# Earlier input loads beside the table build, and a new place for the score matmuls in the last attention pair

A Trainium2 kernel in raw Bass, reviewed for correctness before it was run.

## The reference

~~~python
import numpy as np
import jax
import jax.numpy as jnp
def _softmax(x, axis=-1):
    return jax.nn.softmax(x, axis=axis)
def _gelu(x):
    return jax.nn.gelu(x, approximate=True)
def _silu(x):
    return jax.nn.silu(x)
def _sigmoid(x):
    return jax.nn.sigmoid(x)
def _layernorm(x, axis=-1, eps=1e-05):
    m = jnp.mean(x, axis=axis, keepdims=True)
    v = jnp.var(x, axis=axis, keepdims=True)
    return (x - m) / jnp.sqrt(v + eps)
def _scatter_add(tgt, idx, src, axis=0):
    return tgt.at[idx].add(src)
def _segment_sum(src, seg, n):
    return jax.ops.segment_sum(src, seg, n)
kernel_name = 'mk_vit_tower_cls_d1_tok_img4096_r4_7762e8'
def setup_inputs(seed: int=0):
    np.random.seed(seed)
    _w = jnp.asarray
    def _rec_inputs():
        import jax
        import jax.numpy as jnp
        _rk = jax.random.key(seed)
        x = -0.0064186 + 0.999588 * jax.random.normal(jax.random.fold_in(_rk, 1), (32, 128, 64, 2), jnp.float32)
        cls_tok = 0.02 * jax.random.normal(jax.random.fold_in(_rk, 5), (1, 1, 1024), jnp.float32)
        return (x, cls_tok)
    x, cls_tok = _rec_inputs()
    def _L0_tok_setup():
        import jax, jax.numpy as jnp
        import numpy as np
        import math
        H, N, C, L_VAL = (128, 64, 1, 1024)
        EPS = 1e-07
        def _reciprocal(x, epsilon):
            xc = jnp.conj(x)
            return xc / (x * xc + epsilon)
        key = jax.random.key(seed)
        k1, k2, k3 = jax.random.split(key, 3)
        log_dt = math.log(0.001) + jax.random.uniform(k1, (H,), dtype=jnp.float32) * (math.log(0.1) - math.log(0.001))
        log_dt = jnp.tile(log_dt[:, None], (1, 2))
        lam_im = jax.random.normal(k2, (N,), dtype=jnp.float32)
        Lambda = jnp.stack([-0.5 * jnp.ones((N,), jnp.float32), lam_im], axis=-1)
        W = jax.random.normal(k3, (C, H, N, 2), dtype=jnp.float32)
        return {'log_dt': log_dt, 'Lambda': Lambda, 'W': W, 'L': L_VAL}
    _L0_tok_all = _L0_tok_setup()
    _L0_tok_in = {k: v for k, v in _L0_tok_all.items() if k in ('log_dt', 'Lambda')}
    del _L0_tok_all
    def _L0_attn_setup():
        import jax, jax.numpy as jnp
        import numpy as np
        import math
        HIDDEN = 1024
        N_HEADS = 32
        N_KV_HEADS = 8
        HEAD_DIM = HIDDEN // N_HEADS
        GROUPS = N_HEADS // N_KV_HEADS
        ROPE_THETA = 10000.0
        TOKEN_BUDGET = 128
        INIT_BUDGET = 128
        RECENT_BUDGET = 128
        CHUNK = 16
        B, S = (1, 512)
        def _rotate_half(x):
            x1, x2 = jnp.split(x, 2, axis=-1)
            return jnp.concatenate([-x2, x1], axis=-1)
        def _rope(seq_len, dtype):
            inv_freq = 1.0 / ROPE_THETA ** (jnp.arange(0, HEAD_DIM, 2, dtype=jnp.float32) / HEAD_DIM)
            freqs = jnp.arange(seq_len, dtype=jnp.float32)[:, None] * inv_freq[None, :]
            emb = jnp.concatenate([freqs, freqs], axis=-1)
            return (jnp.cos(emb).astype(dtype), jnp.sin(emb).astype(dtype))
        key = jax.random.key(seed)
        ks = jax.random.split(key, 5)
        sc = 0.02
        return {'hidden_states': jax.random.normal(ks[0], (B, S, HIDDEN), dtype=jnp.float32), 'wq': jax.random.normal(ks[1], (N_HEADS * HEAD_DIM, HIDDEN), dtype=jnp.float32) * sc, 'wk': jax.random.normal(ks[2], (N_KV_HEADS * HEAD_DIM, HIDDEN), dtype=jnp.float32) * sc, 'wv': jax.random.normal(ks[3], (N_KV_HEADS * HEAD_DIM, HIDDEN), dtype=jnp.float32) * sc, 'wo': jax.random.normal(ks[4], (HIDDEN, N_HEADS * HEAD_DIM), dtype=jnp.float32) * sc}
    _L0_attn_all = _L0_attn_setup()
    _L0_attn_in = {k: v for k, v in _L0_attn_all.items() if k in ('wq', 'wk', 'wv', 'wo')}
    del _L0_attn_all
    def _L0_ffn_setup():
        import jax, jax.numpy as jnp
        import numpy as np
        K, OUT, IN = (4, 1024, 1024)
        key = jax.random.key(seed)
        k1, k2, k3 = jax.random.split(key, 3)
        x = jax.random.normal(k1, (4, 512, IN), dtype=jnp.float32)
        bits = jax.random.randint(k2, (K, OUT, IN), 0, 2)
        bases = (2 * bits - 1).astype(jnp.int8)
        alphas = jax.random.uniform(k3, (K, OUT, 1), dtype=jnp.float32)
        return {'x': x, 'bases': bases, 'alphas': alphas}
    _L0_ffn_all = _L0_ffn_setup()
    _L0_ffn_in = {k: v for k, v in _L0_ffn_all.items() if k in ('bases', 'alphas')}
    del _L0_ffn_all
    return {'x': x, 'cls_tok': cls_tok, 'L0_tok_log_dt': _L0_tok_in['log_dt'], 'L0_tok_Lambda': _L0_tok_in['Lambda'], 'L0_attn_wq': _L0_attn_in['wq'], 'L0_attn_wk': _L0_attn_in['wk'], 'L0_attn_wv': _L0_attn_in['wv'], 'L0_attn_wo': _L0_attn_in['wo'], 'L0_ffn_bases': _L0_ffn_in['bases'], 'L0_ffn_alphas': _L0_ffn_in['alphas']}
def reference(x, cls_tok, L0_tok_log_dt, L0_tok_Lambda, L0_attn_wq, L0_attn_wk, L0_attn_wv, L0_attn_wo, L0_ffn_bases, L0_ffn_alphas):
    import jax
    import jax.numpy as jnp
    def _L0_tok_ref(log_dt, Lambda, W, L):
        import jax, jax.numpy as jnp
        import numpy as np
        import math
        H, N, C, L_VAL = (128, 64, 1, 1024)
        EPS = 1e-07
        def _reciprocal(x, epsilon):
            xc = jnp.conj(x)
            return xc / (x * xc + epsilon)
        Lam = Lambda[:, 0] + 1j * Lambda[:, 1]
        Wc = W[..., 0] + 1j * W[..., 1]
        dt = jnp.exp(log_dt)
        dt_Lambda = dt[:, None, 0] * Lambda[None, :, 0] + 1j * (dt[:, None, 1] * Lambda[None, :, 1])
        pos = jnp.arange(L, dtype=jnp.float32)
        gt0 = (Lam.real > 0).astype(dt_Lambda.real.dtype)
        P_max = jax.lax.stop_gradient(dt_Lambda * (gt0 * (L - 1)))
        dt_Lambda_neg = dt_Lambda * (1 - 2 * gt0)
        num = jnp.exp(dt_Lambda_neg) - 1
        den = jnp.exp(dt_Lambda_neg * L) - 1
        Wc = Wc * num * _reciprocal(den * Lam, EPS)
        P = dt_Lambda[..., None] * pos - P_max[..., None]
        K = jnp.einsum('chn,hnl->chl', Wc, jnp.exp(P))
        return K.real.astype(jnp.float32)
    def _L0_attn_ref(hidden_states, wq, wk, wv, wo):
        import jax, jax.numpy as jnp
        import numpy as np
        import math
        HIDDEN = 1024
        N_HEADS = 32
        N_KV_HEADS = 8
        HEAD_DIM = HIDDEN // N_HEADS
        GROUPS = N_HEADS // N_KV_HEADS
        ROPE_THETA = 10000.0
        TOKEN_BUDGET = 128
        INIT_BUDGET = 128
        RECENT_BUDGET = 128
        CHUNK = 16
        B, S = (1, 512)
        def _rotate_half(x):
            x1, x2 = jnp.split(x, 2, axis=-1)
            return jnp.concatenate([-x2, x1], axis=-1)
        def _rope(seq_len, dtype):
            inv_freq = 1.0 / ROPE_THETA ** (jnp.arange(0, HEAD_DIM, 2, dtype=jnp.float32) / HEAD_DIM)
            freqs = jnp.arange(seq_len, dtype=jnp.float32)[:, None] * inv_freq[None, :]
            emb = jnp.concatenate([freqs, freqs], axis=-1)
            return (jnp.cos(emb).astype(dtype), jnp.sin(emb).astype(dtype))
        b, s, _ = hidden_states.shape
        dtype = hidden_states.dtype
        NEG = jnp.finfo(dtype).min
        q = (hidden_states @ wq.T).reshape(b, s, N_HEADS, HEAD_DIM).transpose(0, 2, 1, 3)
        k = (hidden_states @ wk.T).reshape(b, s, N_KV_HEADS, HEAD_DIM).transpose(0, 2, 1, 3)
        v = (hidden_states @ wv.T).reshape(b, s, N_KV_HEADS, HEAD_DIM).transpose(0, 2, 1, 3)
        cos, sin = _rope(s, dtype)
        q = q * cos[None, None] + _rotate_half(q) * sin[None, None]
        k = k * cos[None, None] + _rotate_half(k) * sin[None, None]
        k = jnp.repeat(k, GROUPS, axis=1)
        v = jnp.repeat(v, GROUPS, axis=1)
        scores = jnp.einsum('bhqd,bhkd->bhqk', q, k) / math.sqrt(HEAD_DIM)
        q_pos = jnp.arange(s)[:, None]
        k_pos = jnp.arange(s)[None, :]
        causal = k_pos <= q_pos
        masked = jnp.where(causal[None, None], scores, NEG)
        pad = -s % CHUNK
        padded = jnp.pad(masked, ((0, 0), (0, 0), (0, 0), (0, pad)), constant_values=NEG)
        n_chunks = (s + pad) // CHUNK
        chunk_max = padded.reshape(b, N_HEADS, s, n_chunks, CHUNK).max(axis=-1)
        k_top = min(max(3, TOKEN_BUDGET // CHUNK), n_chunks)
        _, topk_idx = jax.lax.top_k(chunk_max, k_top)
        chunk_mask = jnp.any(topk_idx[..., None] == jnp.arange(n_chunks), axis=-2)
        tok_mask = jnp.repeat(chunk_mask, CHUNK, axis=-1)[..., :s]
        init_mask = k_pos < INIT_BUDGET
        recent_mask = k_pos > q_pos - RECENT_BUDGET
        allowed = causal[None, None] & (tok_mask | init_mask[None, None] | recent_mask[None, None])
        final = jnp.where(allowed, scores, NEG)
        attn = jax.nn.softmax(final, axis=-1)
        out = jnp.einsum('bhqk,bhkd->bhqd', attn, v)
        out = out.transpose(0, 2, 1, 3).reshape(b, s, N_HEADS * HEAD_DIM)
        return out @ wo.T
    def _L0_ffn_ref(x, bases, alphas):
        import jax, jax.numpy as jnp
        import numpy as np
        K, OUT, IN = (4, 1024, 1024)
        W_q = jnp.sum(alphas * bases.astype(x.dtype), axis=0)
        return jnp.einsum('bsi,oi->bso', x, W_q)
    h = _L0_tok_ref(L0_tok_log_dt, L0_tok_Lambda, x, 1024)
    h = jnp.concatenate([jnp.broadcast_to(cls_tok, (h.shape[0], 1, h.shape[2])), h], axis=1)
    h = h + _L0_attn_ref(_layernorm(h, axis=-1), L0_attn_wq, L0_attn_wk, L0_attn_wv, L0_attn_wo)
    h = h + _L0_ffn_ref(_layernorm(h, axis=-1), L0_ffn_bases, L0_ffn_alphas)
    return h
_drawn_inputs = setup_inputs
def setup_inputs(seed=0):
    import zlib
    import numpy as np
    out = dict(_drawn_inputs(seed))
    spreads = {}
    factors = {}
    for name, (base, spread) in spreads.items():
        noise = np.random.default_rng([zlib.crc32(name.encode()), seed]).standard_normal(out[name].shape)
        drawn = base * np.exp(spread * noise) if base else spread * noise
        out[name] = jnp.asarray(drawn.astype(out[name].dtype))
    for name, factor in factors.items():
        out[name] = (out[name] * factor).astype(out[name].dtype)
    return out
~~~

## The kernel before

This version passed the check below.

Parts that the change does not touch are left out, as marked.

~~~python
import math
from contextlib import ExitStack
import numpy as np
import concourse.bass as bass
from concourse import mybir
F32 = mybir.dt.float32
F32R = mybir.dt.float32r
BF16 = mybir.dt.bfloat16
I8 = mybir.dt.int8
ALU = mybir.AluOpType
ACT = mybir.ActivationFunctionType
AX = mybir.AxisListType
P = 128
NB = 32
T = 128
D = 1024
NS = 64
IC = D // P
HD = 32
GROUPS = 4
KVW = 256
QKV = D + 2 * KVW
NA, NBT = 4, 256
NC, ND = 16, 16
EPS_TOK = 1e-7
EPS_LN = 1e-5
TWO_PI = 2.0 * math.pi
MAGIC = 1.5 * 2.0**23
TURN = 6.283185
NEG = -1.0e30
def host_constants():
    half = np.arange(P) // NS
    c = {}
    e = np.concatenate([ND * np.arange(NC), np.arange(ND), NBT * np.arange(NA)])
    c["exps"] = np.tile(e.astype(np.float32), (P, 1))
    top = [0.25, 0, 0.25, 0.5, 0.25, 0, -1]
    bot = [0, 0.25, -0.25, 0.5, 0.25, 0, 1]
    c["shifts"] = np.array([top if x == 0 else bot for x in half], np.float32)
    c["ident"] = np.eye(P, dtype=np.float32)
    q, k = np.arange(T)[:, None], np.arange(T)[None, :]
    c["mask"] = np.where(k <= q, 0.0, NEG).astype(np.float32)
    inv = 1.0 / 10000.0 ** (np.arange(0, HD, 2, dtype=np.float32) / HD)
    f = np.arange(T + 1, dtype=np.float32)[:, None] * inv[None, :].astype(np.float32)
    emb = np.concatenate([f, f], axis=-1)[1:]
    cos, sin = np.cos(emb).T, np.sin(emb).T
    sin = np.concatenate([-sin[: HD // 2], sin[HD // 2:]])
    c["rope"] = np.concatenate([np.tile(cos, (4, 1)), np.tile(sin, (4, 1))], axis=1).astype(np.float32)
    return c
def need(engine, semaphore, value):
    if not (isinstance(value, int) and value <= 0):
        engine.wait_ge(semaphore, value)
def hold(engine, passed):
    engine.sem_inc(passed, 1)
def position_tables(nc, mem, io):
    OB = D // P
    NK = 4
    NP = 3
    with ExitStack() as ctx:
        sb = lambda n, s, d=F32: ctx.enter_context(nc.sbuf_tensor(n, s, d))
        sem = lambda n: ctx.enter_context(nc.semaphore(n))
        H = P
# ... lines 62 to 81 left out
        F = sb("F", [P, 2, H])
        identf = sb("t_ident", [P, P])
        identb = sb("t_identb", [P, P], BF16)
        alpha = [sb(f"alpha{i}", [P, OB * NK]) for i in range(NP)]
        alpha_part = sb("alpha_part", [P, OB * NK, NP], BF16)
        base8 = [sb(f"base8_{i}", [P, NK, D], I8) for i in range(2)]
        base16 = [sb(f"base16_{i}", [P, NK, D], BF16) for i in range(2)]
# ... lines 89 to 92 left out
        pW = [ctx.enter_context(nc.psum_tensor(f"t_pW{i}", [P, IC // 2, P], F32)) for i in range(4)]
# ... lines 94 to 120 left out
        spans = [(segs["Ar"][0], segs["end"][0]), (segs["D1"][0], segs["Ar"][0]), (0, segs["D1"][0])]
        outer_of = lambda v, e0, ne: (v.unsqueeze(2).broadcast_to([P, H, ne]),
                                      eshift[:, e0:e0 + ne].unsqueeze(1).broadcast_to([P, H, ne]))
        grid = lambda v, ne: v.rearrange("p (h e) -> p h e", e=ne)
        @block.sync
        def _(sp):
            sp.dma_start(logdt[:], io["log_dt"].partition_broadcast(P)).then_inc(loaded, 16)
            for half in range(2):
                sp.dma_start(lam[NS * half:NS * half + NS, :], io["Lambda"]).then_inc(loaded, 16)
            sp.dma_start(exps[:], io["exps"]).then_inc(loaded, 16)
            sp.dma_start(shifts[:], io["shifts"]).then_inc(loaded, 16)
            sp.dma_start(alpha[0][:], io["alphas"]).then_inc(alpha_loaded, 16)
            sp.dma_start(identf[:], io["ident"]).then_inc(alpha_loaded, 16)
            def load_wo(n):
                need(sp, wo_low, n - 1)
                sp.dma_start(wo_in[n % 2][:], io["wo"][:, n, :]).then_inc(wo_loaded[n % 2], 16)
            for n in range(2):
                sp.dma_start(base8[n][:], io["bases"][:, n]).then_inc(base_loaded[n], 16)
            for n in range(2):
                load_wo(n)
            def store_parts(n):
                for q in range(2):
                    sp.wait_ge(wf_low, 2 * n + q + 1)
                    for k, name in enumerate(("wfh", "wfl")):
                        dst = io[name][:, 4 * q:4 * q + 4, n * P:(n + 1) * P]
                        sp.dma_start(dst, wf_parts[q][k][:].bitcast(F32)).then_inc(wf_stored[q], 16)
            for n in range(OB):
                if n + 2 >= OB:
                    half = slice(NS * (n % 2), NS * (n % 2) + NS)
                    other = slice(NS * (1 - n % 2), NS * (1 - n % 2) + NS)
                    sp.dma_start(mem["w1"][half], io["W"][half]).then_inc(mem["w_loaded"], 16)
                    sp.dma_start(mem["w2"][half], io["W"][other]).then_inc(mem["w_loaded"], 16)
                sp.wait_ge(wo_low, n + 1)
                for k, name in enumerate(("woh", "wol")):
                    sp.dma_start(io[name][:, n, :], wo_parts[n % 2][k][:].bitcast(F32)).then_inc(wo_stored[n % 2], 16)
                if n + 2 < OB:
                    load_wo(n + 2)
                store_parts(n)
            for i in range(2):
                sp.wait_ge(wo_stored[i], 16 * OB)
                sp.wait_ge(wf_stored[i], 32 * OB)
        @block.tensor
        def _(pe):
            def step(n, i, u):
                pe.wait_ge(cast, n + 1)
                pe.wait_ge(diag_ready, n + 1)
                for q in range(2):
                    need(pe, wf_low, 2 * n + q - 3)
                    for c in range(IC // 2):
                        col = (IC // 2 * q + c) * P
                        for k in range(NK):
                            for part in range(NP):
                                last = nc.tensor.matmul(pW[2 * u + q][:, c, :], base16[u][:, k, col:col + P],
                                                        diag[u][:, NP * k + part, :],
                                                        start=(k + part == 0), stop=(k == NK - 1 and part == NP - 1))
                    last.then_inc(wf_ready, 1)
            for u in range(2):
                step(u, 0, u)
            with pe.Fori(1, OB // 2) as i:
                for u in range(2):
                    step(2 * i + u, i, u)
        @block.gpsimd
        def _(pool):
            n = [0]
            def link(ins):
                n[0] += 1
                ins.then_inc(pool_chain, 1)
                pool.wait_ge(pool_chain, n[0])
            G_ = nc.gpsimd
# ... lines 190 to 195 left out
            def diagonal(b):
                need(pool, wf_ready, 2 * (b - 1))
                v = alpha_part[:, NK * b:NK * (b + 1), :].rearrange("p k r -> p (k r)")
                nc.gpsimd.tensor_tensor(diag[b % 2][:], identb[:].unsqueeze(1).broadcast_to([P, NK * NP, P]),
# ... lines 200 to 209 left out
            last.then_inc(mag_in, 1)
            for b in range(2, OB):
                wo_lower(b - 2)
                diagonal(b)
            for c in range(OB - 2, OB):
                wo_lower(c)
        @block.scalar
        def _(act):
            act.wait_ge(loaded, 80)
            nc.scalar.activation(dt[:], logdt[:], ACT.Exp).then_inc(dt_ready, 1)
            def cast_base(b):
                act.wait_ge(base_loaded[b % 2], 16 * (b // 2 + 1))
                need(act, wf_ready, 2 * (b - 1))
                nc.scalar.activation(base16[b % 2][:], base8[b % 2][:], ACT.Copy).then_inc(cast, 1)
            def load_base(b):
# ... lines 225 to 243 left out
            nc.scalar.activation(em[:], z[:, :, 0, :], ACT.Tanh, scale=0.5).then_inc(tanh_ready, 1)
            for b in range(OB):
                wf_upper(b)
                if b + 2 < OB:
                    cast_base(b + 2)
                if b == 0:
                    act.wait_ge(mag_in, 1)
                    nc.scalar.activation(mag[:], mag[:], ACT.Exp).then_inc(mag_ready, 1)
                if b < 3:
                    lo, hi = spans[b]
                    act.wait_ge(phase_ready, b + 1)
                    nc.scalar.activation(trig[:, lo:hi], trig[:, lo:hi], ACT.Sin, scale=TURN).then_inc(sin_ready, 1)
                if b + 1 < OB:
                    wo_upper(b + 1)
                if b + 4 < OB:
                    load_base(b + 4)
        @block.vector
        def _(dve):
# ... lines 262 to 266 left out
            V = nc.vector
# ... lines 268 to 273 left out
            dve.wait_ge(loaded, 80)
            link(V.tensor_scalar(g[:, 0:1], lam[:, 0:1], 0.0, None, ALU.is_gt))
            V.tensor_scalar(g[:, 1:2], g[:, 0:1], -float(NBT - 1), None, ALU.mult)
            V.tensor_scalar(g[:, 2:3], g[:, 0:1], -float(NBT * (NA - 1)), None, ALU.mult)
            link(V.tensor_scalar(g[:, 3:4], g[:, 0:1], -2.0, 1.0, ALU.mult, ALU.add))
            V.tensor_scalar(eshift[:, 0:NC], exps[:, 0:NC], g[:, 1:2], None, ALU.add)
            V.tensor_copy(eshift[:, NC:NC + ND], exps[:, NC:NC + ND])
            link(V.tensor_scalar(eshift[:, NC + ND:], exps[:, NC + ND:], g[:, 2:3], None, ALU.add))
            dve.wait_ge(dt_ready, 1)
            for i in range(2):
                link(V.tensor_scalar(a[:, i, :], dt[:, i, :], lam[:, i:i + 1], None, ALU.mult))
            link(V.tensor_scalar(turns[:], a[:, 1, :], 1.0 / TWO_PI, None, ALU.mult))
            V.tensor_scalar(z[:, 0], a[:], g[:, 3:4], None, ALU.mult).then_inc(a_ready, 1)
            dve.wait_ge(a_ready, 1)
            V.tensor_scalar(z[:, 1], z[:, 0], float(D), None, ALU.mult).then_inc(z_ready, 1)
            dve.wait_ge(z_ready, 1)
            yy = seg("Y").rearrange("p (s r h) -> p s r h", s=2, r=2)
# ... lines 291 to 354 left out
def token_kernels(nc, mem, io):
    HC = 4
    CH = P // HC
    PIECE = QKV * IC // CH
    NBUF = 2
    with ExitStack() as ctx:
        sb = lambda n, s, d=F32: ctx.enter_context(nc.sbuf_tensor(n, s, d))
        sem = lambda n: ctx.enter_context(nc.semaphore(n))
        w1, w2 = mem["w1"], mem["w2"]
        B = [sb(f"B{i}", [P, HC * NBT]) for i in range(NBUF)]
        B2 = [sb(f"B2_{i}", [P, HC * NBT]) for i in range(NBUF)]
        G = [sb(f"G{i}", [P, HC * NA * NB]) for i in range(NBUF)]
# ... lines 367 to 369 left out
        ps = [ctx.enter_context(nc.psum_tensor(f"kps{i}", [P, HC * NBT], F32)) for i in range(NBUF)]
# ... lines 371 to 421 left out
        def _(pool):
            pool.wait_ge(w_loaded, 64)
            def step(i, u, j):
                need(pool, multiplied, i - 1)
# ... lines 426 to 431 left out
        def _(dve):
            dve.wait_ge(w_loaded, 64)
            def step(i, u, j):
                need(dve, multiplied, i - 1)
# ... lines 436 to 479 left out
def attention(nc, mem, io):
    PAIRS = NB // 2
    W2 = 2 * T
    SCALE = 1.0 / math.sqrt(HD)
    ITEMS = [
# ... lines 485 to 489 left out
    FIRST = ([("x", -1, q) for q in range(4)] + [("cv",), ("ck",), ("cvt",)]
# ... lines 491 to 493 left out
    NFIRST = len(FIRST)
    assert NFIRST % 2 == 1
    PER_STEP = 20
    LAG = 4
    with ExitStack() as ctx:
        sb = lambda n, s, d=F32: ctx.enter_context(nc.sbuf_tensor(n, s, d))
        sem = lambda n: ctx.enter_context(nc.semaphore(n))
# ... lines 501 to 512 left out
        QT = [sb(f"a_QT{i}", [P, IC, W2]) for i in range(2)]
        KT = [sb(f"a_KT{i}", [P, 2, W2]) for i in range(2)]
        V = [sb(f"a_V{i}", [P, 2, KVW]) for i in range(2)]
# ... lines 516 to 528 left out
        pS = [ctx.enter_context(nc.psum_tensor(f"a_pS{j}", [P, 4 * T], F32)) for j in range(4)]
        pT = ctx.enter_context(nc.psum_tensor("a_pT", [P, 4 * T], F32))
        pO = ctx.enter_context(nc.psum_tensor("a_pO", [P, 4 * T], F32))
        pI = [ctx.enter_context(nc.psum_tensor(f"a_pI{j}", [P, 2 * W2], F32))[:, 0:W2] for j in range(2)]
# ... lines 533 to 592 left out
        def _(sp):
# ... lines 594 to 610 left out
            def load_parts():
                sp.wait_ge(item_ready, NFIRST + PER_STEP * (PAIRS - 2) + PER_STEP - 8)
                for name in ("woh", "wol", "wfh"):
                    dst = mem[name].rearrange("p (i n) -> p i n", i=IC).bitcast(F32)
                    sp.dma_start(dst, io[name]).then_inc(mem["parts_loaded"], 16)
            def step(t, par, nxt, rows, norm):
                if isinstance(t, int) and t == PAIRS - 1:
                    load_parts()
# ... lines 619 to 635 left out
        def _(pool):
# ... lines 637 to 642 left out
            def rotate(item, g, pair, r, par, buf):
                if item[0] == "q":
                    pool.wait_ge(item_taken, g + 1)
                else:
                    pool.wait_ge(key_ready, 2 * pair + item[1] + 1)
                out = QT[par][:, item[1], :] if item[0] == "q" else KT[par][:, item[1], :]
                both = lambda ap: ap.rearrange("p (b t) -> p b t", b=2)
                sin = rope[:, 1:2, :].broadcast_to([P, 2, T])
                nc.gpsimd.tensor_tensor(both(rs[buf][:]), both(rs[buf][:]), sin, ALU.mult).then_inc(sin_done, 1)
                pool.wait_ge(sin_done, r + 1)
                nc.gpsimd.tensor_tensor(out, rc[buf][:], rs[buf][:], ALU.add).then_inc(roped, 1)
            def normalize(s, par):
                pool.wait_ge(rec_ready, s + 1)
# ... lines 656 to 669 left out
            for n in range(4, LAG + 2):
                root(n)
            def step(t, par, nxt, rows, norm):
                its = item_list(t, nxt, rows)
                r = 0
                for u in range(4):
                    for k in range(0, 5, 2):
                        if k == 4 and is_unit(4 * t + u - 1):
                            normalize(4 * t + u - 1, (u + 1) % 2)
                        for item, g, half in slot_items(its, u, k):
                            if item[0] in "qk":
                                rotate(item, g, t + 1, 10 * (t + 1) + r, 1 - par, r % 2)
# ... lines 682 to 686 left out
        def _(act):
            def high(item, g, half, par):
                act.wait_ge(item_ready, g + 1)
                b, q = max(item[1], 0) % 2, item[2]
                nc.scalar.activation(xh[par][:, 2 * q:2 * q + 2, b * T:(b + 1) * T],
                                     pI[half].rearrange("p (i t) -> p i t", i=2), ACT.Copy).then_inc(high_ready, 1)
            def exponentials(s, j, par):
                act.wait_ge(bias_ready, 4 * s + j + 1)
# ... lines 695 to 700 left out
            def copy_pt(s, j):
                act.wait_ge(pt_ready, 4 * s + j + 1)
                need(act, pv_done, 4 * s + j - 1)
                nc.scalar.activation(pt[j % 2][:], pT[:], ACT.Copy).then_inc(pt_copied, 1)
            for g, item in enumerate(FIRST):
                if item[0] == "x":
                    high(item, g, g % 2, 1 if item[1] < 0 or item[1] > 1 else 0)
            def step(t, par, nxt, rows, norm):
                its = item_list(t, nxt, rows)
                for u in range(4):
                    s = 4 * t + u
                    soft = lambda *js: [exponentials(s - 1, j, (u + 1) % 2) for j in js if is_unit(s - 1)]
                    copies = lambda *js: [copy_pt(s - 2, j) for j in js if is_unit(s - 2)]
                    soft(0, 1)
                    copies(0)
                    for item, g, half in slot_items(its, u, 1):
                        high(item, g, half, par)
                    soft(2, 3)
                    if is_unit(s - 1):
                        nc.scalar.activation(ecls[(u + 1) % 2][:], nm[(u + 1) % 2][:], ACT.Exp).then_inc(ecls_ready, 1)
                    copies(1)
                    for item, g, half in slot_items(its, u, 3):
                        high(item, g, half, par)
                    copies(2, 3)
            steps(act, step)
        @block.vector
        def _(dve):
            V_ = nc.vector
            both = lambda ap: ap.rearrange("p (b t) -> p b t", b=2)
            def statistics(n, par, loads):
# ... lines 731 to 734 left out
                dve.wait_ge(stats_ready, n + 1)
                need(dve, xn_ready, n)
                hold(dve, passed_vector)
                V_.bn_aggr(mv[:], stats[:]).then_inc(mv_ready, 1)
                dve.wait_ge(mv_ready, n + 1)
                V_.tensor_scalar(mv[:, 1:2], mv[:, 1:2], EPS_LN, None, ALU.add).then_inc(var_eps, 1)
            def normalized(n, par, g_last):
                need(dve, item_ready, g_last + 1)
                dve.wait_ge(rstd_ready, n + 1)
                V_.tensor_scalar(xn[:], xt[par][:], mv[:, 0:1], rstd[:], ALU.subtract, ALU.mult).then_inc(xn_ready, 1)
            def take_rows(item, half, par, n):
                b, q = max(item[1], 0) % 2, item[2]
                dve.wait_ge(high_ready, n + 1)
                hi = xh[par][:, 2 * q:2 * q + 2, b * T:(b + 1) * T].bitcast(F32)
                V_.tensor_tensor(xl[par][:, 2 * q:2 * q + 2, b * T:(b + 1) * T],
                                 pI[half].rearrange("p (i t) -> p i t", i=2), hi,
                                 ALU.subtract).then_inc(item_taken, 1)
            def take(item, g, half, pair, r, par, buf):
                src = pI[half]
                dve.wait_ge(item_ready, g + 1)
                if item[0] == "v":
                    V_.tensor_tensor(V[par][:, item[1], :], src, vrow[:], ALU.subtract).then_inc(item_taken, 1)
                    return
                need(dve, roped, r - 1)
                cos = rope[:, 0:1, :].broadcast_to([P, 2, T])
                V_.tensor_tensor(both(rc[buf][:]), both(src), cos, ALU.mult)
                V_.stream_shuffle(rs[buf][:], src, [(i + HD // 2) % HD for i in range(HD)]).then_inc(item_taken, 1)
                if item[0] == "k":
                    dve.wait_ge(item_taken, g + 1)
                    V_.tensor_scalar(rc[buf][:], rc[buf][:], kcls[:, item[1]:item[1] + 1], None,
                                     ALU.subtract).then_inc(key_ready, 1)
            def mask_scores(s, j, par):
                dve.wait_ge(scored, 4 * s + j + 1)
                if j == 3:
                    need(dve, pt_ready, 4 * (s - 1))
                heads = lambda ap: ap.rearrange("p (m k) -> p m k", m=4)
                v = heads(pr[par][:, 4 * T * j:4 * T * (j + 1)])
                V_.tensor_tensor(v, heads(pS[j][:]), mask[:].unsqueeze(1).broadcast_to([P, 4, T]),
                                 ALU.add).then_inc(masked, 1)
                dve.wait_ge(masked, 4 * s + j + 1)
                V_.tensor_reduce(mx[par][:, 4 * j:4 * j + 4], v, AX.X, ALU.max).then_inc(maxed, 1)
                dve.wait_ge(maxed, 4 * s + j + 1)
                V_.tensor_scalar(nm[par][:, 4 * j:4 * j + 4], mx[par][:, 4 * j:4 * j + 4], -SCALE, 0.0,
                                 ALU.mult, ALU.min).then_inc(bias_ready, 1)
            def reciprocals(s, par):
                dve.wait_ge(exped, 4 * s + 4)
                dve.wait_ge(ecls_ready, s + 1)
                V_.tensor_tensor(sums[par][:], sums[par][:], ecls[par][:], ALU.add).then_inc(summed, 1)
                dve.wait_ge(summed, s + 1)
                V_.reciprocal(rec[par][:], sums[par][:]).then_inc(rec_ready, 1)
            dve.wait_ge(const_loaded, 48)
            rows_par = lambda item: 1 if item[1] < 0 or item[1] > 1 else 0
            last_of = {item[1]: g for g, item in enumerate(FIRST) if item[0] == "x"}
            statistics(0, 1, 1)
            normalized(0, 1, -1)
            statistics(1, 0, 1)
            r = n = 0
            for g, item in enumerate(FIRST):
                if item[0] == "x":
                    take_rows(item, g % 2, rows_par(item), n)
                    n += 1
                    if item[2] == 3:
                        tile = item[1] + 2
                        normalized(tile, (tile - 1) % 2, g)
                        if tile < LAG + 1:
                            statistics(tile + 1, tile % 2, (tile + 1) // 2 + (1 if tile % 2 == 0 else 1))
                    continue
                dve.wait_ge(item_ready, g + 1)
# ... lines 803 to 807 left out
                elif item[0] == "cvt":
                    V_.tensor_copy(vcol[:], src).then_inc(item_taken, 1)
                    dve.wait_ge(item_taken, g + 1)
                    for kb in range(2):
                        V_.tensor_copy(ob[kb][:], vcol[:, kb:kb + 1].broadcast_to([P, 4 * T])).then_inc(o_ready, 1)
                else:
                    take(item, g, g % 2, 0, r, 0, r % 2)
                    r += item[0] != "v"
            def step(t, par, nxt, rows, norm):
                its = item_list(t, nxt, rows)
                r = [0]
                def takes(u, k):
                    for item, g, half in slot_items(its, u, k):
                        if item[0] == "x":
                            take_rows(item, half, par, 20 + 8 * t + 4 * item[1] + item[2])
                        else:
                            take(item, g, half, t + 1, 10 * (t + 1) + r[0], 1 - par, r[0] % 2)
                            r[0] += item[0] != "v"
                for u in range(4):
                    s = 4 * t + u
                    q = (u + 1) % 2
                    soft = lambda *js: [mask_scores(s - 1, j, q) for j in js if is_unit(s - 1)]
                    soft(0, 1)
                    takes(u, 0)
                    if is_unit(s - 3):
                        take_output(s - 3, *earlier(t, u, 3))
                    soft(2)
                    takes(u, 1)
                    soft(3)
                    takes(u, 2)
                    if is_unit(s - 1):
                        reciprocals(s - 1, q)
                    takes(u, 3)
                    takes(u, 4)
                    b = norms_batch(t, u)
                    if norm and exists(b):
                        bpar = (u // 2 + LAG + 1) % 2
                        if u % 2 == 0:
                            statistics(b + 1, bpar, loads(b, u, t))
                        else:
                            g_last = [g for item, g, _ in slot_items(its, u, 3) if item[0] == "x"]
                            normalized(b + 1, bpar, g_last[0])
            def loads(b, u, t):
                return t + (LAG + 1 + u // 2) // 2 + 1 + (1 if (u // 2 + LAG + 1) % 2 == 1 else 0)
            def take_output(s, t, u):
                dve.wait_ge(pv_done, 4 * s + 4)
                dve.wait_ge(o_stored[u % 2], 16 * (2 * t + u // 2 + 1))
                V_.tensor_scalar(ob[u % 2][:], pO[:], vcol[:, u % 2:u % 2 + 1], None, ALU.add).then_inc(o_ready, 1)
            steps(dve, step)
        @block.tensor
        def _(pe):
# ... lines 859 to 865 left out
                return last
            def product(item, g, half, par, all_taken=False):
                need(pe, item_taken, g if all_taken else g - 1)
                out = pI[half]
                X = (xh[par], xl[par])
                W = (wh, wl)
                if item[0] == "x":
                    b, q = max(item[1], 0) % 2, item[2]
                    for i in range(2):
                        last = nc.tensor.transpose(out[:, i * T:(i + 1) * T],
                                                   xn[:, (2 * q + i) * P:(2 * q + i + 1) * P], ident[:])
                elif item[0] == "q":
                    last = three(out, lambda k, i: W[k][:, i, item[1] * P:(item[1] + 1) * P],
                                 lambda k, i: X[k][:, i, :])
                elif item[0] == "k":
                    c = D + item[1] * P
                    last = three(out, lambda k, i: W[k][:, i, c:c + P], lambda k, i: X[k][:, i, :])
                elif item[0] in ("v", "cv"):
                    b = item[1] if item[0] == "v" else 0
                    last = three(out, lambda k, i: X[k][:, i, b * T:(b + 1) * T],
                                 lambda k, i: W[k][:, i, D + KVW:D + 2 * KVW])
                else:
                    for kb in range(2):
                        c = D + kb * P + (KVW if item[0] == "cvt" else 0)
                        last = three(out[:, 2 * kb:2 * kb + 2], lambda k, i: W[k][:, i, c:c + P],
                                     lambda k, i: X[k][:, i, 0:2])
                last.then_inc(item_ready, 1)
            def scores(s, u, par):
                b, kb = u // 2, u % 2
                for m in range(4):
                    for j in range(4):
                        rows = slice(HD * j, HD * (j + 1))
                        if m == 0:
                            need(pe, masked, 4 * s + j - 3)
                        last = nc.tensor.matmul(pS[j][:, m * T:(m + 1) * T],
                                                QT[par][rows, 4 * kb + m, b * T:(b + 1) * T],
                                                KT[par][rows, kb, b * T:(b + 1) * T], start=True, stop=True)
                        if m == 3:
                            last.then_inc(scored, 1)
            def transposed(s, j, par):
                pe.wait_ge(normed, 4 * s + j + 1)
                need(pe, pt_copied, 4 * s + j)
                for m in range(4):
                    i = 4 * j + m
                    last = nc.tensor.transpose(pT[:, m * T:(m + 1) * T], pr[par][:, i * T:(i + 1) * T], ident[:])
                last.then_inc(pt_ready, 1)
            def weighted(s, j, u, par):
                b, kb = u // 2, u % 2
                pe.wait_ge(pt_copied, 4 * s + j + 1)
                if j == 0:
                    need(pe, o_ready, s + 2)
                c = HD * (4 * kb + j)
                nc.tensor.matmul(pO[HD * j:HD * (j + 1), :], V[par][:, b, c:c + HD], pt[j % 2][:],
                                 start=True, stop=True).then_inc(pv_done, 1)
            seen = False
            for g, item in enumerate(FIRST):
                if item[0] == "x":
                    pe.wait_ge(xn_ready, item[1] + 2)
                    product(item, g, g % 2, 1 if item[1] < 0 or item[1] > 1 else 0)
                else:
                    fresh = FIRST[g - 1][0] == "x"
                    product(item, g, g % 2, 1 if item[0][0] == "c" else 0, all_taken=fresh)
            def step(t, par, nxt, rows, norm):
                its = item_list(t, nxt, rows)
                def products(u, k):
                    for item, g, half in slot_items(its, u, k):
                        if item[0] == "x":
                            pe.wait_ge(xn_ready, 2 * t + LAG + item[1] + 2)
                            product(item, g, half, par)
                        else:
                            product(item, g, half, 1 - par, all_taken=isinstance(g, int) and g == NFIRST)
                for u in range(4):
                    s = 4 * t + u
                    w = earlier(t, u, 2)
                    tr = lambda j: transposed(s - 2, j, u % 2) if is_unit(s - 2) else None
                    wt = lambda j: weighted(s - 2, j, w[1], par if u >= 2 else 1 - par) if is_unit(s - 2) else None
                    products(u, 0)
                    if is_unit(s - 3):
                        weighted(s - 3, 3, earlier(t, u, 3)[1], par if u >= 3 else 1 - par)
                    tr(0)
                    products(u, 1)
                    products(u, 2)
                    wt(0)
                    tr(1)
                    products(u, 3)
                    products(u, 4)
                    wt(1)
                    tr(2)
                    if is_unit(s):
                        if u < 2:
                            pe.wait_ge(roped, 10 * t + (5 if u == 0 else 10))
                        scores(s, u, par)
                    wt(2)
                    tr(3)
            steps(pe, step)
def feed_forward(nc, mem, io):
    TILES = NB + 1
    HALF = D // 2
    with ExitStack() as ctx:
        sb = lambda n, s, d=F32: ctx.enter_context(nc.sbuf_tensor(n, s, d))
        sem = lambda n: ctx.enter_context(nc.semaphore(n))
        mem["wfl"] = sb("g_wfl", [P, IC * D], F32R)[:]
        ident = sb("g_ident", [P, P])
        at = [sb(f"g_at{i}", [P, D]) for i in range(2)]
        x = [sb(f"g_x{i}", [P, D]) for i in range(2)]
        ah = sb("g_ah", [P, IC, T], F32R)
        al = sb("g_al", [P, IC, T], F32R)
        h2 = [sb(f"g_h{i}", [P, D]) for i in range(3)]
        xn = sb("g_xn", [P, D])
        xh = sb("g_xh", [P, IC, T], F32R)
        xl = sb("g_xl", [P, IC, T], F32R)
        stats = sb("g_stats", [P, 2, 6])
        mv = sb("g_mv", [P, 2])
        rstd = sb("g_rstd", [P, 1])
        minus_half = sb("g_minus_half", [P, 1])
        pP = ctx.enter_context(nc.psum_tensor("g_pP", [P, D], F32))
        pX = ctx.enter_context(nc.psum_tensor("g_pX", [P, D], F32))
        pF = ctx.enter_context(nc.psum_tensor("g_pF", [P, D], F32))
        woh, wol, wfh, wfl = (mem[k].rearrange("p (i n) -> p i n", i=IC) for k in ("woh", "wol", "wfh", "wfl"))
# ... lines 985 to 1006 left out
        U = 6
# ... lines 1008 to 1019 left out
        def _(sp):
            sp.dma_start(ident[:], io["ident"]).then_inc(const_loaded, 16)
            def load(b, u):
                need(sp, al_ready, b - 1)
                src = io["attn"][bass.ds(b, 1)].rearrange("o p n -> (o p) n")
                sp.dma_start(at[u % 2][:], src).then_inc(at_loaded[u % 2], 16)
                need(sp, h_ready, 2 * (b - 1))
                src = io["x_tok"][bass.ds(b, 1)].rearrange("o t d -> (o t) d")
                sp.dma_start(x[u % 2][:], src).then_inc(x_loaded[u % 2], 16)
# ... lines 1029 to 1031 left out
            def step(b, u, i):
                if not (isinstance(b, int) and b + 2 >= TILES):
                    load(b + 2, u)
                sp.wait_ge(y_ready, 2 * (b + 1))
                if isinstance(b, int) and b == NB:
                    sp.dma_start(io["out"][:, 0, :], h2[u % 3][0:NB, :]).then_inc(stored[u % 3], 16)
                else:
                    dst = io["out"][bass.ds(b, 1), 1:T + 1, :].rearrange("o t d -> (o t) d")
                    sp.dma_start(dst, h2[u % 3][:]).then_inc(stored[u % 3], 16)
# ... lines 1041 to 1052 left out
        def _(act):
            def high_attn(b, u, loads):
                act.wait_ge(at_loaded[u % 2], 16 * loads)
                need(act, projected, 2 * b)
                nc.scalar.activation(ah[:].rearrange("p i t -> p (i t)"), at[u % 2][:], ACT.Copy).then_inc(ah_ready, 1)
            high_attn(0, 0, 1)
            high_attn(1, 1, 1)
            def step(b, u, i):
                for h in range(2):
                    act.wait_ge(transposed, 2 * b + h + 1)
                    need(act, fed, 2 * b)
                    nc.scalar.activation(xh[:, 4 * h:4 * h + 4, :], pX[:, HALF * h:HALF * (h + 1)].rearrange(
                        "p (i t) -> p i t", i=4), ACT.Copy).then_inc(xh_ready, 1)
                if not (isinstance(b, int) and b + 2 >= TILES):
                    high_attn(b + 2, u, loads_of(u + 2, i))
            tiles(act, step)
        @block.vector
        def _(dve):
            V_ = nc.vector
# ... lines 1072 to 1075 left out
            def residual_and_norm(b, u, i):
                dve.wait_ge(x_loaded[u % 2], 16 * loads_of(u, i))
                need(dve, stored[u % 3], 16 * (2 * i + u // 3))
                hb = h2[u % 3]
                for h in range(2):
# ... lines 1081 to 1091 left out
                dve.wait_ge(mv_ready, b + 1)
                V_.tensor_scalar(mv[:, 1:2], mv[:, 1:2], EPS_LN, None, ALU.add).then_inc(var_eps, 1)
                dve.wait_ge(rstd_ready, b + 1)
                need(dve, transposed, 2 * b)
# ... lines 1096 to 1147 left out
def build(nc, io):
    with ExitStack() as ctx:
        keep = lambda c, n, s, d=F32: c.enter_context(nc.sbuf_tensor(n, s, d))[:]
        io["x_tok"] = nc.dram_tensor("x_tok", [NB + 1, T, D], F32, kind="Internal").ap()
        io["attn"] = nc.dram_tensor("attn", [NB + 1, P, D], F32, kind="Internal").ap()
        for name in ("woh", "wol", "wfh", "wfl"):
            io[name] = nc.dram_tensor(name, [P, IC, D], F32, kind="Internal").ap()
        mem = {}
        mem["parts_loaded"] = ctx.enter_context(nc.semaphore("parts_loaded"))
        with ExitStack() as tabs:
# ... lines 1158 to 1163 left out
            mem["w_loaded"] = tabs.enter_context(nc.semaphore("w_loaded"))
# ... lines 1165 to 1169 left out
            W = IC * QKV
            region = ctx.enter_context(nc.sbuf_tensor("weights", [P, 2 * W], F32R, side="right"))
# ... lines 1172 to 1177 left out
def kernel(x, cls_tok, L0_tok_log_dt, L0_tok_Lambda, L0_attn_wq, L0_attn_wk, L0_attn_wv, L0_attn_wo,
# ... lines 1179 to 1199 left out
    for name, a in arrays.items():
        io[name] = nc.dram_tensor("in_" + name, a.shape, mybir.dt.from_np(a.dtype), kind="ExternalInput").ap()
    io["out"] = nc.dram_tensor("out_tokens", (NB, T + 1, D), F32, kind="ExternalOutput").ap()
# ... lines 1203 to 1206 left out
~~~

## The change

The load of the token kernel's W operands moves from the last two trips of the table phase's store loop to the first two, so the data is resident well before the token kernels start. In the last attention pair there are no projection products left for the tensor engine, so the score matmuls are issued earlier in each unit, ahead of the weighted sums of an older unit. The mask step now waits chunk by chunk for the transposes that still read the probability buffer, which is what the new order needs.

~~~diff
--- before.py
+++ after.py
@@ -144,19 +144,19 @@
                     for k, name in enumerate(("wfh", "wfl")):
                         dst = io[name][:, 4 * q:4 * q + 4, n * P:(n + 1) * P]
                         sp.dma_start(dst, wf_parts[q][k][:].bitcast(F32)).then_inc(wf_stored[q], 16)
             for n in range(OB):
-                if n + 2 >= OB:
-                    half = slice(NS * (n % 2), NS * (n % 2) + NS)
-                    other = slice(NS * (1 - n % 2), NS * (1 - n % 2) + NS)
-                    sp.dma_start(mem["w1"][half], io["W"][half]).then_inc(mem["w_loaded"], 16)
-                    sp.dma_start(mem["w2"][half], io["W"][other]).then_inc(mem["w_loaded"], 16)
                 sp.wait_ge(wo_low, n + 1)
                 for k, name in enumerate(("woh", "wol")):
                     sp.dma_start(io[name][:, n, :], wo_parts[n % 2][k][:].bitcast(F32)).then_inc(wo_stored[n % 2], 16)
                 if n + 2 < OB:
                     load_wo(n + 2)
                 store_parts(n)
+                if n < 2:
+                    half = slice(NS * n, NS * n + NS)
+                    other = slice(NS * (1 - n), NS * (1 - n) + NS)
+                    sp.dma_start(mem["w1"][half], io["W"][half]).then_inc(mem["w_loaded"], 16)
+                    sp.dma_start(mem["w2"][half], io["W"][other]).then_inc(mem["w_loaded"], 16)
             for i in range(2):
                 sp.wait_ge(wo_stored[i], 16 * OB)
                 sp.wait_ge(wf_stored[i], 32 * OB)
         @block.tensor
@@ -764,10 +764,9 @@
                     V_.tensor_scalar(rc[buf][:], rc[buf][:], kcls[:, item[1]:item[1] + 1], None,
                                      ALU.subtract).then_inc(key_ready, 1)
             def mask_scores(s, j, par):
                 dve.wait_ge(scored, 4 * s + j + 1)
-                if j == 3:
-                    need(dve, pt_ready, 4 * (s - 1))
+                need(dve, pt_ready, 4 * (s - 2) + j + 1)
                 heads = lambda ap: ap.rearrange("p (m k) -> p m k", m=4)
                 v = heads(pr[par][:, 4 * T * j:4 * T * (j + 1)])
                 V_.tensor_tensor(v, heads(pS[j][:]), mask[:].unsqueeze(1).broadcast_to([P, 4, T]),
                                  ALU.add).then_inc(masked, 1)
@@ -889,9 +888,11 @@
                         c = D + kb * P + (KVW if item[0] == "cvt" else 0)
                         last = three(out[:, 2 * kb:2 * kb + 2], lambda k, i: W[k][:, i, c:c + P],
                                      lambda k, i: X[k][:, i, 0:2])
                 last.then_inc(item_ready, 1)
-            def scores(s, u, par):
+            def scores(s, t, u, par):
+                if u < 2:
+                    pe.wait_ge(roped, 10 * t + (5 if u == 0 else 10))
                 b, kb = u // 2, u % 2
                 for m in range(4):
                     for j in range(4):
                         rows = slice(HD * j, HD * (j + 1))
@@ -916,9 +917,8 @@
                     need(pe, o_ready, s + 2)
                 c = HD * (4 * kb + j)
                 nc.tensor.matmul(pO[HD * j:HD * (j + 1), :], V[par][:, b, c:c + HD], pt[j % 2][:],
                                  start=True, stop=True).then_inc(pv_done, 1)
-            seen = False
             for g, item in enumerate(FIRST):
                 if item[0] == "x":
                     pe.wait_ge(xn_ready, item[1] + 2)
                     product(item, g, g % 2, 1 if item[1] < 0 or item[1] > 1 else 0)
@@ -938,24 +938,25 @@
                     s = 4 * t + u
                     w = earlier(t, u, 2)
                     tr = lambda j: transposed(s - 2, j, u % 2) if is_unit(s - 2) else None
                     wt = lambda j: weighted(s - 2, j, w[1], par if u >= 2 else 1 - par) if is_unit(s - 2) else None
+                    sc = lambda u: scores(s, t, u, par) if is_unit(s) else None
                     products(u, 0)
                     if is_unit(s - 3):
                         weighted(s - 3, 3, earlier(t, u, 3)[1], par if u >= 3 else 1 - par)
                     tr(0)
                     products(u, 1)
                     products(u, 2)
+                    if not nxt:
+                        sc(u)
                     wt(0)
                     tr(1)
                     products(u, 3)
                     products(u, 4)
                     wt(1)
                     tr(2)
-                    if is_unit(s):
-                        if u < 2:
-                            pe.wait_ge(roped, 10 * t + (5 if u == 0 else 10))
-                        scores(s, u, par)
+                    if nxt:
+                        sc(u)
                     wt(2)
                     tr(3)
             steps(pe, step)
 def feed_forward(nc, mem, io):
~~~

## The check

The check is the build for the chip, then a run in the instruction-level simulator with its race detector on. The run must end, and the outputs must be finite and agree with the reference within bounds. The ways it can end:

A. it passes
B. a data race: two accesses to the same memory (SBUF, PSUM or DRAM) that nothing orders, a PSUM bank conflict among them
C. a semaphore race: a wait that different increments can meet, or an increment or clear that is not ordered with a wait and can change what the wait sees
D. deadlock or hang: instructions wait on each other for ever, whether the build finds the cycle, the simulator stops, or the run times out
E. NaN or inf turns up in an output or on the way
F. wrong values: finite, but they differ from the reference by more than the check allows
G. a read of memory that was never written or still holds another tile's data, or an access out of bounds
H. the build refuses the kernel: no space, an operand or instruction that the hardware rules do not allow, or a check of the builder such as low-precision accumulation
I. the chip stops the program with an error

## The review, before the run

**W loads.** The old trips n = 6, 7 gave `n % 2` = 0, 1. The new n = 0, 1 gives the same `half` and `other` slices, so the same four DMAs run. `w_loaded` still reaches 4 × 16 = 64, and both readers shown wait for all of it (`pool.wait_ge(w_loaded, 64)`, and the same on `dve`). No wait takes a partial value, so the completion order of the DMAs does not matter. SP does not wait for these loads, so `load_wo` and the stores keep their order and counts.

The open point is whether anything in the table phase uses the storage of `mem["w1"]` or `mem["w2"]` as scratch. Their allocation is not shown. The visible scratch comes from `sb(...)` in its own stack, and no visible line of `position_tables` touches them otherwise. This is the place that deserves the least trust.

**`pr` reuse.** `mask_scores(s, j, par)` overwrites columns `4*T*j` to `4*T*(j+1)` of `pr[par]`. These were last read by `transposed(s-2, j)`, with i = 4j..4j+3, the same columns. That transpose brings `pt_ready` to 4(s-2)+j+1, exactly the new wait.
- The old code waited only at j = 3, because scores followed tr(0) to tr(2) in PE order.
- With scores after tr(0) only, chunks 1 to 3 need their own wait, and they have it.
- At j = 3 the value 4(s-2)+4 equals the old 4(s-1).
- For units 0 and 1 the value is at most 0, and `need` skips it.

**Other per-parity buffers.**
- `rec[par]` is rewritten only after the j = 3 wait, which implies all four `normed` counts of unit s-2, so the pool has finished reading it.
- `nm` is covered by DVE's own earlier waits on `exped` and `ecls_ready` in `reciprocals(s-2)`, and `sums` and `ecls` by ACT's wait on `bias_ready` of unit s, which DVE raises after `reciprocals(s-2)`.

**PSUM.** `scores(s)` writes `pS[j]` after `need(pe, masked, 4*s + j - 3)`, which is the DVE read of the same bank for unit s-1. `pT`, `pO`, `pS` and `pI` are separate full-bank allocations, eight in all, so the new order causes no bank sharing.

**QT and KT.** The `roped` wait moved inside `scores` with the same values: 155 and 160 for t = 15. Those rotations run in step 14. Units u = 2, 3 inherit the wait in PE order. No next pair exists, so nothing overwrites `QT` or `KT`.

**Deadlock, last pair, unit s.** PE runs weighted(s-3,3), tr(s-2,0), scores(s), then the rest.
- scores(s) needs `masked` from mask_scores(s-1, 0..3). Those need scored(s-1) and tr(s-3, 0..3), all in PE's previous unit.
- DVE's `take_output(s-3)` sits between those masks. It needs weighted(s-3,3), which PE issues before scores(s).
- weighted(s-3,3) needs ACT's copy of (s-3,3), from ACT's previous unit.
- tr(s-2,0) needs normalize(s-2) from the pool's previous unit. That goes back through `rec_ready` to exponentials(s-2), which sit behind only copy_pt(s-3,0).
- copy_pt(s-3,0) needs tr(s-3,0), issued before scores(s-1).
- wt(s-2,0) needs `o_ready` ≥ s, which is take_output(s-3) again.

With s = 60 the chain closes through step 14, whose order is unchanged. In the drain step `is_unit(64)` must be false, as it already had to be, and mask_scores(63) needs tr(61, j) from unit 63 of PE. No cycle appears.

**Semaphores.** `pt_ready` is incremented only by PE, in program order, so each threshold names one increment. The steady-state waits added for j = 0..2 are already implied by `scored`.

**Build and numerics.** `seen` was unused. `scores` has one caller, and the lambda is called within its own iteration, so it captures the right `s`. The arithmetic, operands and start flags of the matmuls are the same.

Chances: A 86%, B 6%, C 2%, D 3%, E 0.5%, F 1%, G 0.5%, H 1%, I 0%.

Forecast: A

## The result

The version passed the check.

## An earlier try

An earlier version of this change failed with a data race:

~~~text
RaceCondition: Single-core race (core 0)
WRITE(a_pr0) without proper synchronization with prior op READ(a_pr0) which is PE instruction #8158, but this WRITE is only synchronized with PE instructions through #8154.
Prior Instruction I-10747 :  PE Matmult wait:S[a_pt_copied]>=233 out=[dt.float32@a_pT_set:[[512, 128], [1, 128]]] in=[dt.float32@a_ident_set:[[128, 128], [1, 128]], dt.float32@a_pr0_set+512:[[2048, 128], [1, 128]]] start_tensor_calc=True stop_tensor_calc=True is_transpose=True tile_size=(128, 128) tile_position=(0, 0) 
Current Instruction I-6070 : DVE TensorTensor wait:S[a_scored]>=242 out=[dt.float32@a_pr0_set+512:[[2048, 128], [1, 512]]] in=[dt.float32@a_pS1_set:[[512, 128], [1, 512]], dt.float32@a_mask_set:[[128, 128], [0, 4], [1, 128]]] op=AluOpType.add  update:S[a_masked]++1
~~~

From that version to this one:

~~~diff
--- before.py
+++ after.py
@@ -759,20 +759,19 @@
                 cos = rope[:, 0:1, :].broadcast_to([P, 2, T])
                 V_.tensor_tensor(both(rc[buf][:]), both(src), cos, ALU.mult)
                 V_.stream_shuffle(rs[buf][:], src, [(i + HD // 2) % HD for i in range(HD)]).then_inc(item_taken, 1)
                 if item[0] == "k":
                     dve.wait_ge(item_taken, g + 1)
                     V_.tensor_scalar(rc[buf][:], rc[buf][:], kcls[:, item[1]:item[1] + 1], None,
                                      ALU.subtract).then_inc(key_ready, 1)
             def mask_scores(s, j, par):
                 dve.wait_ge(scored, 4 * s + j + 1)
-                if j == 3:
-                    need(dve, pt_ready, 4 * (s - 1))
+                need(dve, pt_ready, 4 * (s - 2) + j + 1)
                 heads = lambda ap: ap.rearrange("p (m k) -> p m k", m=4)
                 v = heads(pr[par][:, 4 * T * j:4 * T * (j + 1)])
                 V_.tensor_tensor(v, heads(pS[j][:]), mask[:].unsqueeze(1).broadcast_to([P, 4, T]),
                                  ALU.add).then_inc(masked, 1)
                 dve.wait_ge(masked, 4 * s + j + 1)
                 V_.tensor_reduce(mx[par][:, 4 * j:4 * j + 4], v, AX.X, ALU.max).then_inc(maxed, 1)
                 dve.wait_ge(maxed, 4 * s + j + 1)
                 V_.tensor_scalar(nm[par][:, 4 * j:4 * j + 4], mx[par][:, 4 * j:4 * j + 4], -SCALE, 0.0,
                                  ALU.mult, ALU.min).then_inc(bias_ready, 1)
~~~

## Which parts matter

Each of these was run through the same check:

- the change without its part at lines 148 to 152 (from `if n + 2 >= OB:`) of the kernel before: passed the check
- the change without its part at lines 159 to 159 (from `for i in range(2):`) of the kernel before: deadlocked ("DeadlockException: Deadlock detected! / simulate(): machine quiescent with 12 timeline(s) still parked — deadlock: /   core 0 I-1002: parked on SemWait { wait: SyncWait { sync_type: semaphore, id: 101, ant_name: Some("w_loaded"), wait_mode: sem_ge_imm, wait_value: Some(64), wait_reg: None }, receive_overhead_ns: 35 }")

## Why

**The probability buffer `pr`.** This is the riskiest place. `mask_scores(s, j, par)` overwrites columns `4 * T * j` to `4 * T * (j + 1)` of `pr[par]`. The last readers there are the transposes of `transposed(s - 2, j, ...)`, which take blocks i = 4j to 4j + 3.

In the kernel before, the tensor engine's order in a unit was tr(0), tr(1), tr(2), `scores`, wt(2), tr(3). A wait on `scored` therefore implied that the transposes of chunks 0 to 2 had finished. It did not imply chunk 3, and the old code waited at j = 3. With `if not nxt: sc(u)` placed before `wt(0)` and `tr(1)`, `scored` implies only chunk 0.

**The earlier try decides this.** It differs from the passing version only in the wait of `mask_scores`. Its error reads as follows:
- The DVE write waits for `a_scored` >= 242 = 4·60 + 1 + 1, so s = 60 and j = 1. Its output starts at column 512 of `a_pr0`.
- The PE read waits for `a_pt_copied` >= 233 = 4·58 + 1, so it belongs to `transposed(58, 1)`, from the same column.
- Unit 60 is t = 15, u = 0, the first unit of the last of 16 pairs, where the new order begins.
- The write was ordered through PE instruction #8154 and the read is #8158. If matmuls alone are counted, #8154 is the closing score matmul of j = 1. Those of j = 2 and j = 3, then wt(0), then the first transpose of tr(1) follow it.

The line `need(dve, pt_ready, 4 * (s - 2) + j + 1)` now asks for 4·58 + 2 = 234. That is the count after the last transpose of chunk 1, since `last.then_inc(pt_ready, 1)` fires once per chunk in PE order. At j = 3 it equals the old 4(s − 1). For units 0 and 1 it is at most 0, so `need` issues no wait.

**No cycle from the new waits.** DVE waits for tr(s−2, 1) in its unit s + 1. PE issues that transpose in unit s, after scores(s) and wt(s−2, 0).
- scores(s) needs `masked` for unit s − 1, which DVE produces in its unit s.
- wt(s−2, 0) needs `o_ready` >= s. The two increments of the "cvt" item plus take_output(0) to take_output(s − 3) give exactly s, and the last of these is also in DVE's unit s.
- That take_output needs weighted(s−3, 3), which PE issues before scores(s).

So each of these DVE operations stands earlier in DVE's order than the new wait. As far as the code is shown, the transpose's own waits on `normed` and `pt_copied` lead back to DVE's units s − 1 and s, which are earlier too. A threshold one chunk too high, with `j + 2`, would ask chunk j for the next chunk's transpose (not run).

**Score inputs and banks.** The `roped` wait moved into `scores` with its values unchanged, 10t + 5 and 10t + 10, so each unit waits for the same rotations of QT and KT as before. `need(pe, masked, 4 * s + j - 3)` still holds each `pS[j]` until DVE has read the previous unit's scores.

**The W loads.** Trips 0 and 1 give the same slices as trips 6 and 7 did, and four DMAs bring `w_loaded` to 64. The Trainium skill's page "DMA: Bandwidth & Descriptors" says that only the full increment means the data has landed, and 64 is the full total here.
- With the new block left out, the run deadlocked on `w_loaded` >= 64. In code order the only increments shown stand in SP's table loop, before the waits of `token_kernels`, so without those loads nothing can satisfy the waits.
- With the old block kept as well, the run passed. That run reloads the data late, which could hide damage to the early copy. The full version has no reload, and its pass showed no such damage.

**Not settled.** No run drops the wait for j = 2 alone. By PE order j = 0 needs none. For j = 2 and j = 3, DVE has by then passed the wait of take_output(s − 2) for `pv_done` >= 4(s − 2) + 4. PE raises that count in weighted(s − 2, 3), after the last transpose of unit s − 2, so by the code j = 1 is the chunk that needs the new wait. The allocation of `w1` and `w2` is left out above.

## On a chip

Nothing shown was run on a chip, so neither the timing gain nor the ordering there has been measured. The review's and this text's ordering argument rests on the code: semaphore increments attached to the matmuls, and a separate PSUM tensor `pS[j]` for each 32-row group of the scores. The Trainium skill's page "PSUM — Partial Sum Buffer" says different row tiles must not write one bank at the same time.

## The review in hindsight

The forecast was right. The step that decided it is "The old code waited only at j = 3, because scores followed tr(0) to tr(2) in PE order", followed by "With scores after tr(0) only, chunks 1 to 3 need their own wait, and they have it." The earlier try failed on this point, at s = 60, j = 1. For chunks 2 and 3 the review asked for more than the code needs: DVE's wait in take_output(s − 2), which stands before them, already covers them. The review also checked that the new threshold equals the old one at j = 3, and it traced the last pair for a cycle instead of assuming that a new wait is harmless.

It gave least trust to the storage of `w1` and `w2`, since their allocation is left out. That was a fair open point, and the pass closed it for this check. The `pr` argument stayed symbolic. Putting in unit 60 (t = 15, u = 0), where the threshold for chunk 1 is 234, would have shown which instruction the new wait covers.

## What to carry to other kernels

When one engine's instructions are reordered, list every wait on another engine that was left out because the old order implied it. Here moving the score matmuls ahead of two chunks' transposes removed an implied ordering from the mask step, and the reported race lies in the last pair, where the order differs. When a load is moved, check that its total increments still equal what the waits ask for: dropping the moved loads deadlocked the run on that count.
